# Linear attention with fused router: key tiles handled in pairs, tensor-engine order reshuffled, layer-norm statistics rescheduled

A Trainium2 kernel in raw Bass, reviewed for correctness before it was run.

## The reference

~~~python
import numpy as np
import jax
import jax.numpy as jnp
def _softmax(x, axis=-1):
    return jax.nn.softmax(x, axis=axis)
def _gelu(x):
    return jax.nn.gelu(x, approximate=True)
def _silu(x):
    return jax.nn.silu(x)
def _sigmoid(x):
    return jax.nn.sigmoid(x)
def _layernorm(x, axis=-1, eps=1e-05):
    m = jnp.mean(x, axis=axis, keepdims=True)
    v = jnp.var(x, axis=axis, keepdims=True)
    return (x - m) / jnp.sqrt(v + eps)
def _scatter_add(tgt, idx, src, axis=0):
    return tgt.at[idx].add(src)
def _segment_sum(src, seg, n):
    return jax.ops.segment_sum(src, seg, n)
kernel_name = 'mk_macaron_d2_jaxref_r4_fb6e44'
def setup_inputs(seed: int=0):
    np.random.seed(seed)
    _w = jnp.asarray
    def _L0_attn_setup():
        import jax, jax.numpy as jnp
        import numpy as np
        N_HEAD = 16
        L_PARAM = 2
        def _build_sets(T, Lp):
            sets = []
            L = 2 ** Lp
            while L <= T:
                for i in range(T // L):
                    sets.append((i * L, (i + 1) * L - 1))
                L *= 2
            return np.asarray(sets, dtype=np.int32)
        def _get_slice(x_cum, l_idx, r_idx):
            r = x_cum[:, :, r_idx, :]
            l = x_cum[:, :, l_idx - 1, :] * (l_idx >= 1)[None, None, :, None]
            return r - l
        key = jax.random.key(seed)
        k1, k2, k3 = jax.random.split(key, 3)
        B, T, C = (2, 512, 256)
        x = jax.random.normal(k1, (B, T, C), dtype=jnp.float32)
        W_attn = jax.random.normal(k2, (3 * C, C), dtype=jnp.float32) * 0.02
        W_proj = jax.random.normal(k3, (C, C), dtype=jnp.float32) * 0.02
        return {'x': x, 'W_attn': W_attn, 'W_proj': W_proj}
    _L0_attn_in = _L0_attn_setup()
    def _L0_ffn_setup():
        import jax, jax.numpy as jnp
        import numpy as np
        INT4_QMAX = 7.0
        def simulate_quantize_int4(w):
            scale = jnp.max(jnp.abs(w)) / INT4_QMAX
            q = jnp.clip(jnp.round(w / scale), -8.0, 7.0)
            return q * scale
        key = jax.random.key(seed)
        k_x, k_w, k_bias, k_a, k_b = jax.random.split(key, 5)
        d_in, features, rank = (256, 256, 16)
        x = jax.random.normal(k_x, (4, 2048, d_in), dtype=jnp.float32)
        kernel = jax.random.normal(k_w, (d_in, features), dtype=jnp.float32)
        bias = jax.random.normal(k_bias, (features,), dtype=jnp.float32)
        a = jax.random.normal(k_a, (d_in, rank), dtype=jnp.float32) * (1.0 / np.sqrt(d_in))
        b = jax.random.normal(k_b, (rank, features), dtype=jnp.float32) * 0.01
        return {'x': x, 'kernel': kernel, 'bias': bias, 'a': a, 'b': b}
    _L0_ffn_in = _L0_ffn_setup()
    def _L1_attn_setup():
        import jax, jax.numpy as jnp
        import numpy as np
        DIM = 256
        B, N = (8, 1024)
        EPS = 1e-06
        key = jax.random.key(seed)
        k1, k2, k3, k4 = jax.random.split(key, 4)
        x = jax.random.normal(k1, (B, N, DIM), dtype=jnp.float32)
        s = 1.0 / np.sqrt(DIM)
        W_qkv = jax.random.uniform(k2, (3 * DIM, DIM), jnp.float32, -s, s)
        W_out = jax.random.uniform(k3, (DIM, DIM), jnp.float32, -s, s)
        b_out = jax.random.uniform(k4, (DIM,), jnp.float32, -s, s)
        return {'x': x, 'W_qkv': W_qkv, 'W_out': W_out, 'b_out': b_out}
    _L1_attn_in = _L1_attn_setup()
    def _L1_ffn_setup():
        import jax, jax.numpy as jnp
        import numpy as np
        E, G, TOPK = (32, 16, 2)
        HID, INTER, A_INTER = (256, 512, 128)
        CAP_FACTOR = 1.25
        SCALE = 0.05
        def _stats(x):
            mean = x.mean(-1, keepdims=True)
            std = jnp.std(x, axis=-1, keepdims=True, ddof=1)
            mn = x.min(-1, keepdims=True)
            mx = x.max(-1, keepdims=True)
            l2 = jnp.linalg.norm(x, axis=-1, keepdims=True)
            sp = (jnp.abs(x) < 1e-06).astype(x.dtype).mean(-1, keepdims=True)
            return jnp.concatenate([mean, std, mn, mx, l2, sp], -1)
        key = jax.random.key(seed)
        ks = jax.random.split(key, 8)
        B, N = (4, 256)
        s = lambda k, shape, sc: jax.random.normal(k, shape, jnp.float32) * sc
        return {'x': jax.random.normal(ks[0], (B, N, HID), jnp.float32), 'r1_w': s(ks[1], (HID // 2, HID + 6), 0.02), 'r1_b': jnp.zeros((HID // 2,), jnp.float32), 'r2_w': s(ks[2], (E, HID // 2), 0.02), 'w_up': s(ks[3], (E, 2 * INTER, HID), 0.02), 'w_down': s(ks[4], (E, HID, INTER), 0.02), 'a_up': s(ks[5], (G, 2 * A_INTER, HID), 0.02), 'a_down': s(ks[6], (G, HID, A_INTER), 0.02)}
    _L1_ffn_in = _L1_ffn_setup()
    _d = {'L0_attn_x': _L0_attn_in['x'], 'L0_attn_W_attn': _L0_attn_in['W_attn'], 'L0_attn_W_proj': _L0_attn_in['W_proj'], 'L0_ffn_kernel': _L0_ffn_in['kernel'], 'L0_ffn_bias': _L0_ffn_in['bias'], 'L0_ffn_a': _L0_ffn_in['a'], 'L0_ffn_b': _L0_ffn_in['b'], 'L1_attn_W_qkv': _L1_attn_in['W_qkv'], 'L1_attn_W_out': _L1_attn_in['W_out'], 'L1_attn_b_out': _L1_attn_in['b_out'], 'L1_ffn_r1_w': _L1_ffn_in['r1_w'], 'L1_ffn_r1_b': _L1_ffn_in['r1_b'], 'L1_ffn_r2_w': _L1_ffn_in['r2_w'], 'L1_ffn_w_up': _L1_ffn_in['w_up'], 'L1_ffn_w_down': _L1_ffn_in['w_down'], 'L1_ffn_a_up': _L1_ffn_in['a_up'], 'L1_ffn_a_down': _L1_ffn_in['a_down']}
    _x0 = _d['L0_attn_x']
    _d['L0_attn_x'] = jax.random.normal(jax.random.fold_in(jax.random.key(seed), 1), (4, 1024, 256), dtype=_x0.dtype)
    del _x0
    return _d
def reference(L0_attn_x, L0_attn_W_attn, L0_attn_W_proj, L0_ffn_kernel, L0_ffn_bias, L0_ffn_a, L0_ffn_b, L1_attn_W_qkv, L1_attn_W_out, L1_attn_b_out, L1_ffn_r1_w, L1_ffn_r1_b, L1_ffn_r2_w, L1_ffn_w_up, L1_ffn_w_down, L1_ffn_a_up, L1_ffn_a_down):
    def _L0_attn_ref(x, W_attn, W_proj):
        import jax, jax.numpy as jnp
        import numpy as np
        N_HEAD = 16
        L_PARAM = 2
        def _build_sets(T, Lp):
            sets = []
            L = 2 ** Lp
            while L <= T:
                for i in range(T // L):
                    sets.append((i * L, (i + 1) * L - 1))
                L *= 2
            return np.asarray(sets, dtype=np.int32)
        def _get_slice(x_cum, l_idx, r_idx):
            r = x_cum[:, :, r_idx, :]
            l = x_cum[:, :, l_idx - 1, :] * (l_idx >= 1)[None, None, :, None]
            return r - l
        B, T, C = x.shape
        nh, hs = (N_HEAD, C // N_HEAD)
        scale = 1.0 / np.sqrt(hs).astype(np.float32)
        qkv = x @ W_attn.T
        q, k, v = jnp.split(qkv, 3, axis=2)
        q = q.reshape(B, T, nh, hs).transpose(0, 2, 1, 3)
        k = k.reshape(B, T, nh, hs).transpose(0, 2, 1, 3)
        v = v.reshape(B, T, nh, hs).transpose(0, 2, 1, 3)
        k_cum = jnp.cumsum(k, axis=2)
        v_cum = jnp.cumsum(v, axis=2)
        sets = _build_sets(T, L_PARAM)
        l_idx = jnp.asarray(sets[:, 0])
        r_idx = jnp.asarray(sets[:, 1])
        K = _get_slice(k_cum, l_idx, r_idx)
        V = _get_slice(v_cum, l_idx, r_idx)
        t = jnp.arange(T)
        mask = t[:, None] >= r_idx[None, :]
        att_logits = jnp.einsum('bhtd,bhsd->bhts', q, K) * scale
        att_logits = jnp.where(mask[None, None], att_logits, -jnp.inf)
        Lmin = 2 ** L_PARAM
        tail_len = t % Lmin + 1
        l_tail = t - tail_len + 1
        K_tail = _get_slice(k_cum, l_tail, t)
        V_tail = _get_slice(v_cum, l_tail, t)
        att_tail = jnp.sum(q * K_tail, axis=-1) * scale
        logits = jnp.concatenate([att_logits, att_tail[..., None]], axis=-1)
        att = jax.nn.softmax(logits, axis=-1)
        out = jnp.einsum('bhts,bhsd->bhtd', att[..., :-1], V) + att[..., -1:] * V_tail
        out = out.transpose(0, 2, 1, 3).reshape(B, T, C)
        return out @ W_proj.T
    def _L0_ffn_ref(x, kernel, bias, a, b):
        import jax, jax.numpy as jnp
        import numpy as np
        INT4_QMAX = 7.0
        def simulate_quantize_int4(w):
            scale = jnp.max(jnp.abs(w)) / INT4_QMAX
            q = jnp.clip(jnp.round(w / scale), -8.0, 7.0)
            return q * scale
        w = simulate_quantize_int4(kernel)
        y = jnp.einsum('bsd,df->bsf', x, w) + bias
        lora = jnp.einsum('bsr,rf->bsf', jnp.einsum('bsd,dr->bsr', x, a), b)
        return y + lora
    def _L1_attn_ref(x, W_qkv, W_out, b_out):
        import jax, jax.numpy as jnp
        import numpy as np
        DIM = 256
        B, N = (8, 1024)
        EPS = 1e-06
        qkv = jnp.einsum('bnd,ed->bne', x, W_qkv)
        q, k, v = jnp.split(qkv, 3, axis=-1)
        q = jax.nn.relu(q) + EPS
        k = jax.nn.relu(k) + EPS
        kv = jnp.einsum('bnd,bne->bde', k, v)
        z = 1.0 / (jnp.einsum('bnd,bd->bn', q, k.sum(axis=1)) + EPS)
        attn = jnp.einsum('bnd,bde,bn->bne', q, kv, z)
        return jnp.einsum('bne,fe->bnf', attn, W_out) + b_out
    def _L1_ffn_ref(x, r1_w, r1_b, r2_w, w_up, w_down, a_up, a_down):
        import jax, jax.numpy as jnp
        import numpy as np
        E, G, TOPK = (32, 16, 2)
        HID, INTER, A_INTER = (256, 512, 128)
        CAP_FACTOR = 1.25
        SCALE = 0.05
        def _stats(x):
            mean = x.mean(-1, keepdims=True)
            std = jnp.std(x, axis=-1, keepdims=True, ddof=1)
            mn = x.min(-1, keepdims=True)
            mx = x.max(-1, keepdims=True)
            l2 = jnp.linalg.norm(x, axis=-1, keepdims=True)
            sp = (jnp.abs(x) < 1e-06).astype(x.dtype).mean(-1, keepdims=True)
            return jnp.concatenate([mean, std, mn, mx, l2, sp], -1)
        B, N, C = x.shape
        xf = x.reshape(-1, C)
        T = xf.shape[0]
        cap = int(CAP_FACTOR * T / E)
        ri = jnp.concatenate([xf, _stats(xf)], -1)
        h = jax.nn.gelu(ri @ r1_w.T + r1_b, approximate=False)
        probs = jax.nn.softmax(h @ r2_w.T, -1)
        topp, topi = jax.lax.top_k(probs, TOPK)
        wnorm = topp / topp.sum(-1, keepdims=True)
        eids = jnp.arange(E)
        hit = topi[..., None] == eids
        routed = hit.any(1)
        Wc = jnp.where(hit, wnorm[..., None], 0.0).sum(1)
        score = jnp.where(routed, probs, -jnp.inf)
        idx = jnp.argsort(-score, axis=0)[:cap].T
        valid = jnp.take_along_axis(routed.T, idx, 1)
        w = jnp.take_along_axis(Wc.T, idx, 1) * valid
        xe = xf[idx]
        up = jnp.einsum('eci,eji->ecj', xe, w_up)
        gate, upv = jnp.split(up, 2, axis=-1)
        hact = jax.nn.silu(gate) * upv
        ye = jnp.einsum('ecj,eoj->eco', hact, w_down)
        out = jnp.zeros((T, C), xf.dtype).at[idx.reshape(-1)].add((w[..., None] * ye).reshape(-1, C))
        Wmask = jnp.zeros((T, E), xf.dtype).at[idx, eids[:, None]].add(w)
        gw = SCALE * Wmask.reshape(T, G, E // G).sum(-1)
        aup = jnp.einsum('tc,gjc->tgj', xf, a_up)
        ag, av = jnp.split(aup, 2, axis=-1)
        ah = jax.nn.silu(ag) * av
        ay = jnp.einsum('tgj,goj->tgo', ah, a_down)
        out = out + jnp.einsum('tg,tgo->to', gw, ay)
        return out.reshape(B, N, C)
    x = L0_attn_x
    x = x + 0.5 * _L0_ffn_ref(_layernorm(x, axis=-1), L0_ffn_kernel, L0_ffn_bias, L0_ffn_a, L0_ffn_b)
    x = x + _L0_attn_ref(_layernorm(x, axis=-1), L0_attn_W_attn, L0_attn_W_proj)
    x = x + 0.5 * _L0_ffn_ref(_layernorm(x, axis=-1), L0_ffn_kernel, L0_ffn_bias, L0_ffn_a, L0_ffn_b)
    x = x + 0.5 * _L1_ffn_ref(_layernorm(x, axis=-1), L1_ffn_r1_w, L1_ffn_r1_b, L1_ffn_r2_w, L1_ffn_w_up, L1_ffn_w_down, L1_ffn_a_up, L1_ffn_a_down)
    x = x + _L1_attn_ref(_layernorm(x, axis=-1), L1_attn_W_qkv, L1_attn_W_out, L1_attn_b_out)
    x = x + 0.5 * _L1_ffn_ref(_layernorm(x, axis=-1), L1_ffn_r1_w, L1_ffn_r1_b, L1_ffn_r2_w, L1_ffn_w_up, L1_ffn_w_down, L1_ffn_a_up, L1_ffn_a_down)
    return x
_drawn_inputs = setup_inputs
def setup_inputs(seed=0):
    import zlib
    import numpy as np
    out = dict(_drawn_inputs(seed))
    spreads = {'L1_ffn_r1_b': (0.0, 0.8)}
    factors = {'L0_ffn_a': 8.0,
     'L0_ffn_b': 8.0,
     'L1_attn_W_qkv': 8.0,
     'L1_attn_W_out': 8.0,
     'L1_attn_b_out': 8.0,
     'L1_ffn_r1_w': 8.0,
     'L1_ffn_r2_w': 8.0,
     'L1_ffn_w_up': 8.0,
     'L1_ffn_w_down': 8.0,
     'L1_ffn_a_up': 8.0,
     'L1_ffn_a_down': 8.0}
    for name, (base, spread) in spreads.items():
        noise = np.random.default_rng([zlib.crc32(name.encode()), seed]).standard_normal(out[name].shape)
        drawn = base * np.exp(spread * noise) if base else spread * noise
        out[name] = jnp.asarray(drawn.astype(out[name].dtype))
    for name, factor in factors.items():
        out[name] = (out[name] * factor).astype(out[name].dtype)
    return out
~~~

## The kernel before

This version passed the check below.

Parts that the change does not touch are left out, as marked.

~~~python
import collections
import itertools
from contextlib import ExitStack
import concourse.bass as bass
from concourse import mybir
ALU = mybir.AluOpType
ACT = mybir.ActivationFunctionType
F32 = mybir.dt.float32
BF16 = mybir.dt.bfloat16
I32 = mybir.dt.int32
AX_X = mybir.AxisListType.X
RMAX = bass.bass_isa.ReduceOp.max
P = 128
BATCH, SEQ, C = 4, 1024, 256
TOKENS = BATCH * SEQ
TILES = TOKENS // P
CC = C // P
GT = 4
GROUP = GT * P
GROUPS = TILES // GT
LN_EPS = 1e-5
class Shared:
    pass
class Stage:
    def __init__(self, nc, name):
        self.nc, self.name, self.ctx, self.sems = nc, name, ExitStack(), []
    def sb(self, name, shape, dt=F32):
        return self.ctx.enter_context(self.nc.sbuf_tensor(f"{self.name}_{name}", shape, dt))
    def sem(self, name):
        self.sems.append(self.nc.alloc_semaphore(name=f"{self.name}_{name}"))
# ... lines 31 to 48 left out
def tile_stats(nc, s, tile0):
    for k in range(GT):
        ins = nc.vector.bn_stats(s.stats[:, tile0 + k, :], s.x[:, tile0 + k, :])
    return ins
def mean_and_var(nc, chain, stats, mean, var, tmp):
    m0, m1, v0, v1 = (stats[:, :, i] for i in (1, 4, 2, 5))
    nc.vector.tensor_tensor(mean, m0, m1, ALU.add)
# ... lines 56 to 76 left out
def first_ffn(nc, s, o, w_dram, b_dram, a_dram, lora_b_dram, x_dram):
    st = Stage(nc, "ffn1")
    sb, sem = st.sb, st.sem
    RANK = a_dram.shape[0]
# ... lines 81 to 102 left out
    LORA, SMALL = 6, 7
    ARRIVED = [(0, 1), (1, 1)] + [(g, 2) for g in range(2, GROUPS, 2)]
    VARS = ARRIVED + [(g, 2) for g in range(0, GROUPS, 2)]
    SHIFT_OF = {g: n + 1 for n, (first, many) in enumerate(ARRIVED) for g in range(first, first + many)}
    def tiles_of(g, many):
        return slice(GT * g, GT * (g + many))
    with nc.Block(no_gpsimd_drain=True) as block:
# ... lines 110 to 184 left out
        def _(v):
            chain = Chain(v, dve)
            def stats(g):
                v.wait_ge(x_in[g], 16)
                return tile_stats(nc, s, GT * g)
# ... lines 190 to 258 left out
        def _(pe):
            def turn(g):
                u = u_t[g]
                pe.wait_ge(normed, g + 1)
                pe.wait_ge(taken[u.bank], u.before(0))
                transpose_group(nc, s, u.bank, xn[:, g % 2]).then_inc(full[u.bank], 1)
            def multiply(g):
                u = u_m[g]
                pe.wait_ge(taken[u_t[g].bank], u_t[g].after(0))
                pe.wait_ge(taken[u.bank], u.before(0))
                for k in range(GT):
                    out = s.ps[:, u.bank + k // 2, (k % 2) * C:(k % 2 + 1) * C]
# ... lines 271 to 297 left out
        def _(act):
# ... lines 299 to 307 left out
            def copy(g):
                u = u_t[g]
                act.wait_ge(full[u.bank], u.after(0))
                if g >= 2:
                    act.wait_ge(full[u_m[g - 2].bank], u_m[g - 2].after(0))
                nc.scalar.copy(xnT[:, g % 2], s.ps[:, u.bank:u.bank + 2, :]).then_inc(taken[u.bank], 1)
            norm(0)
            norm(1)
# ... lines 316 to 320 left out
def alloc_shared(nc, s):
    s.x = nc.alloc_sbuf_tensor("x_res", [P, TILES, C], F32)
    s.stats = nc.alloc_sbuf_tensor("x_stats", [P, TILES, 6], F32)
    s.mean = nc.alloc_sbuf_tensor("mean", [P, TILES], F32)
    s.vtmp = nc.alloc_sbuf_tensor("var_tmp", [P, TILES], F32)
    s.veps = nc.alloc_sbuf_tensor("var_eps", [P, TILES], F32)
    s.rstd = nc.alloc_sbuf_tensor("rstd", [P, TILES], F32)
    s.mhalf = nc.alloc_sbuf_tensor("minus_half", [P, TILES], F32)
    s.ident = nc.alloc_sbuf_tensor("ident", [P, P], F32)
    s.identb = nc.alloc_sbuf_tensor("ident_bf16", [P, P], BF16)
    s.ffn_w = nc.alloc_sbuf_tensor("ffn_w", [P, CC, C], F32)
    s.ffn_bias = nc.alloc_sbuf_tensor("ffn_bias", [P, C], F32)
    s.ps = nc.alloc_psum_tensor("psum", [P, 8, 512], F32)
HEADS, HD = 16, 16
QUAD = 4
QUADS = HEADS // QUAD
BT = SEQ // P
BG = SEQ // GROUP
SETS = SEQ // 2
SC = SETS // P
MASKED = -1e30
NPART = 3
Q_PARTS = (0, 0, 1, 0, 2, 1)
K_PARTS = (0, 1, 0, 2, 0, 1)
MROW = len(Q_PARTS) * HD
class Use:
    def __init__(self, bank, n, per):
        self.bank, self.n, self.per = bank, n, per
    def before(self, turn):
        return turn * self.per[self.bank] + self.n + 1
    def after(self, turn):
# ... lines 352 to 368 left out
def alloc_attention(nc):
# ... lines 370 to 379 left out
    o.q_parts = nc.dram_tensor("q_parts", (BATCH, NPART, C, SEQ), BF16, kind="Internal").ap()
    o.k_parts = nc.dram_tensor("k_parts", (BATCH, NPART, C, SETS), BF16, kind="Internal").ap()
    o.v_tails = nc.dram_tensor("v_tails", (BATCH, P, BT, C), F32, kind="Internal").ap()
# ... lines 383 to 396 left out
def attention_front(nc, s, o, wqkv_dram):
# ... lines 398 to 443 left out
    with nc.Block(no_gpsimd_drain=True) as block:
# ... lines 445 to 563 left out
        def _(pe):
            def mm_group(u, pairs):
                pe.wait_ge(taken[u.bank], u.before(0))
                for out, lhsT, rhs in pairs:
                    for c in range(CC):
                        ins = nc.tensor.matmul(out, lhsT(c), rhs(c), start=(c == 0), stop=(c == CC - 1))
                ins.then_inc(full[u.bank], 1)
            def turn(b):
                for g in range(BG):
                    pe.wait_ge(normed, BG * b + g + 1)
                    for c in range(CC):
                        u = u_T[b, g, c]
                        pe.wait_ge(taken[u.bank], u.before(0))
                        for k in range(GT):
                            ins = nc.tensor.transpose(s.ps[:, u.bank, k * P:(k + 1) * P],
                                                      xn[:, GT * g + k, c * P:(c + 1) * P], s.ident[:])
                        ins.then_inc(full[u.bank], 1)
            def batch(b):
# ... lines 582 to 607 left out
                u = u_tl[b]
                pe.wait_ge(taken[u.bank], u.before(0))
                for k in range(BT):
                    for f in range(CC):
# ... lines 612 to 659 left out
def attention_main(nc, s, o, wproj_dram, router_drams):
    st = Stage(nc, "attnm")
    sb, sem = st.sb, st.sem
    RQ, NPROB = 5, 12
    NQ = BATCH * QUADS
# ... lines 665 to 680 left out
    A_TILES = [(0, 1), (2, 3), (4,), (5,), (6,), (7,)]
    B_BLOCKS = [(0, 0, 0), (0, 1, 256), (1, 0, 0), (1, 1, 0), (1, 2, 0), (1, 3, 256)]
    NI = QUAD * len(A_TILES)
# ... lines 684 to 712 left out
    STEPS = list(steps())
# ... lines 714 to 733 left out
    LAST = BATCH - 1
    for k in range(BT):
        u_ot[LAST, k], u_ont[LAST, k], u_out[LAST, k] = banks.use(k % 2), banks.use(2 + k % 2), banks.use(4 + k % 2)
    BLOCKS = [(q, t) for kind, q, h, t in STEPS if kind == "B" and h == 0]
    B_ORDER = {(q, h, t): n for n, (q, h, t) in enumerate((q, h, t) for kind, q, h, t in STEPS if kind == "B")}
# ... lines 739 to 743 left out
    HAT = 16 * (len(K_PARTS) + len(Q_PARTS))
    with nc.Block(no_gpsimd_drain=True) as block:
# ... lines 746 to 870 left out
        def _(pe):
            def scores_a(n, h, t):
                u, r = u_a[n, h, t], n % RQ
                pe.wait_ge(taken[u.bank], u.before(0))
                for i, tile in enumerate(A_TILES[t]):
                    width = (tile // 2 + 1) * P
# ... lines 877 to 882 left out
            def scores_b(n, h, t):
                u, r, (g, j, at) = u_b[n, h, t], n % RQ, B_BLOCKS[t]
                pe.wait_ge(taken[u.bank], u.before(0))
                if j >= 2 * g:
                    nc.tensor.matmul(s.ps[:, u.bank, at:at + 2 * P], s.identb[:], o.mask_st[:], start=True, stop=False,
# ... lines 888 to 891 left out
            def values(n, t):
                g, j, at = B_BLOCKS[t]
                u = u_o[n, g]
                if j == 0:
                    pe.wait_ge(taken[u.bank], u.before(0))
                for h in range(QUAD):
                    i = B_ORDER[n, h, t]
# ... lines 899 to 904 left out
            def turn_m(n):
                pe.wait_ge(m_split, n + 1)
                pe.wait_ge(taken[7], u_m[n].before(0))
                dst = s.ps[0:NPART * QUAD, 7, :].bitcast(BF16)
                for k in range(BT):
                    ins = nc.tensor.transpose(dst[:, k * P:(k + 1) * P], m_part[:, n % 2, k, :], s.identb[:])
                ins.then_inc(full[7], 1)
            def out_turn(b, k):
                u = u_ot[b, k]
                if k == 0:
                    for g in range(BG):
                        made = u_o[QUADS * b + QUADS - 1, g]
                        pe.wait_ge(taken[made.bank], made.after(0))
                pe.wait_ge(taken[u.bank], u.before(0))
                for q in range(QUADS):
                    ins = nc.tensor.transpose(s.ps[:, u.bank, q * P:(q + 1) * P], oT[:, b % 2, q, k * P:(k + 1) * P], s.ident[:])
                ins.then_inc(full[u.bank], 1)
            def on_turn(b, k):
                u = u_ont[b, k]
                pe.wait_ge(on_made, BT * b + k + 1)
                pe.wait_ge(taken[u.bank], u.before(0))
                for c in range(CC):
                    ins = nc.tensor.transpose(s.ps[:, u.bank, c * P:(c + 1) * P], on[:, k % 2, c * P:(c + 1) * P], s.ident[:])
                ins.then_inc(full[u.bank], 1)
            def project(b, k):
                u = u_out[b, k]
                if (b, k) == (0, 0):
                    pe.wait_ge(wp_in, 16)
                pe.wait_ge(taken[u_ont[b, k].bank], u_ont[b, k].after(0))
                pe.wait_ge(taken[u.bank], u.before(0))
                for c in range(CC):
                    ins = nc.tensor.matmul(s.ps[:, u.bank, 0:C], onT[:, k % 2, c, :], wp[:, c, :], start=(c == 0), stop=(c == CC - 1))
# ... lines 937 to 972 left out
        def _(act):
# ... lines 974 to 993 left out
            for kind, n, h, t in STEPS:
                if kind == "B":
                    if h == 0 and blocks >= 3:
# ... lines 997 to 1000 left out
                        else:
                            used += 1
                            act.wait_ge(probs_used, used)
                    u, i, at = u_b[n, h, t], B_ORDER[n, h, t], B_BLOCKS[t][2]
                    act.wait_ge(full[u.bank], u.after(0))
# ... lines 1006 to 1024 left out
EXPERTS, INTER, GROUPS_A, A_INTER = 32, 512, 16, 128
CAP = int(1.25 * TOKENS / EXPERTS)
SLOTS = EXPERTS * CAP
SCALE_A = 0.05
HIDDEN = C // 2
STATS = 5
PAIRS = (INTER + A_INTER) // P
EQ = 4
ST_TILES = EQ * CAP // P
SLOT_TILES = SLOTS // P
ROW = C + 16
SPARE = ST_TILES * P
QUADS_E = EXPERTS // EQ
VALUES = 2
HALF = EXPERTS // 2
PARTS = P // HALF
PT = TILES // PARTS
COLS = PT * P
HIGH = [4 ** k for k in range(6, -1, -1)]
LOW = [4 ** k for k in range(7, -1, -1)]
ROUNDS = len(HIGH) + len(LOW)
FETCH = [(0, 4), (1, 2), (3,)]
TAIL = EQ
SIDE, HOTS = 4, 8
# ... lines 1049 to 1104 left out
def alloc_moe(nc, s):
# ... lines 1106 to 1124 left out
    s.xn_rows = nc.dram_tensor("xn_rows", (TOKENS, ROW), F32, kind="Internal").ap()
    s.x_sum = nc.dram_tensor("x_sum", (TOKENS + SPARE, C), F32, kind="Internal").ap()
# ... lines 1127 to 1423 left out
class RouterFront:
    RING = 3
# ... lines 1426 to 1445 left out
    def store(self, sp, g):
        sp.wait_ge(self.var_made, g + 1)
        sp.dma_start(self.total_view[g], self.s.x[:, GT * g:GT * g + GT, :]).then_inc(self.m.x_kept, 16)
        sp.wait_ge(self.normed, g + 1)
        sp.dma_start(self.rows_view[g], self.xn[:, g % self.RING]).then_inc(self.rows_out[g % self.RING], 16)
    def stored(self, sp):
        for i in range(self.RING):
            sp.wait_ge(self.rows_out[i], 16 * len(range(i, GROUPS, self.RING)))
    def rstd(self, pool, g):
        s, sl = self.s, slice(GT * g, GT * g + GT)
# ... lines 1456 to 1473 left out
    def norm(self, v, g, k):
        s, tile = self.s, GT * g + k
        if k == 0 and g >= self.RING:
            v.wait_ge(self.rows_out[g % self.RING], 16 * (g // self.RING))
            v.wait_ge(self.abs_made, g - self.RING + 1)
            for c in range(CC):
                u = self.u_x[g - self.RING, c]
# ... lines 1481 to 1498 left out
    def absolute(self, act, g):
        act.wait_ge(self.normed, g + 1)
        if g >= 2:
            act.wait_ge(self.counted, g - 1)
        self.nc.scalar.activation(self.size[:, g % 2], self.xn[:, g % self.RING], ACT.Abs).then_inc(self.abs_made, 1)
    def under(self, act, g):
        act.wait_ge(self.abs_made, g + 1)
# ... lines 1506 to 1516 left out
    def copy_x(self, act, g):
        if g >= 2:
            act.wait_ge(self.full[self.u_h[g - 2].bank], self.u_h[g - 2].after(0))
        for c in range(CC):
            u = self.u_x[g, c]
            act.wait_ge(self.full[u.bank], u.after(0))
            self.nc.scalar.copy(self.xnT[:, g % 2, c, :], self.s.ps[:, u.bank, :]).then_inc(self.taken[u.bank], 1)
    def copy_s(self, act, g):
        u = self.u_s[g]
# ... lines 1526 to 1541 left out
    def turn_x(self, pe, g):
        pe.wait_ge(self.normed, g + 1)
        for c in range(CC):
            u = self.u_x[g, c]
            pe.wait_ge(self.taken[u.bank], u.before(0))
            for k in range(GT):
                ins = self.nc.tensor.transpose(self.s.ps[:, u.bank, k * P:(k + 1) * P],
                                               self.xn[:, g % self.RING, k, c * P:(c + 1) * P], self.s.ident[:])
            ins.then_inc(self.full[u.bank], 1)
    def turn_s(self, pe, g):
        u = self.u_s[g]
        pe.wait_ge(self.stat_made, g + 1)
        pe.wait_ge(self.taken[u.bank], u.before(0))
        for k in range(GT):
            ins = self.nc.tensor.transpose(self.s.ps[0:STATS, u.bank, k * P:(k + 1) * P], self.stat[:, g % 3, k, :], self.s.ident[:])
        ins.then_inc(self.full[u.bank], 1)
    def hidden(self, pe, g):
        u, s = self.u_h[g], self.s
        for before in (self.u_x[g, 0], self.u_x[g, 1], self.u_s[g]):
            pe.wait_ge(self.taken[before.bank], before.after(0))
        pe.wait_ge(self.taken[u.bank], u.before(0))
        for c in range(CC):
            self.nc.tensor.matmul(s.ps[:, u.bank, :], s.r1[:, c, :], self.xnT[:, g % 2, c, :], start=(c == 0), stop=False)
        self.nc.tensor.matmul(s.ps[:, u.bank, :], s.r1s[:], self.statT[:, g % 2], start=False, stop=True).then_inc(self.full[u.bank], 1)
    def logits(self, pe, g):
        u, s = self.u_l[g], self.s
        pe.wait_ge(self.taken[self.u_h[g].bank], self.u_h[g].after(0))
        pe.wait_ge(self.taken[u.bank], u.before(0))
        for k in range(GT):
            ins = self.nc.tensor.matmul(s.ps[:, u.bank, k * EXPERTS:(k + 1) * EXPERTS], self.hT[:, g % 2, k * P:(k + 1) * P],
# ... lines 1572 to 1579 left out
class Picks:
    STEPS = 11
# ... lines 1582 to 1618 left out
PICKED = slice(0, TILES - 2 * GT)
def ffn_router(nc, s, name, m):
# ... lines 1621 to 1630 left out
    PARTLY = slice(0, 2 * GT), slice(2 * GT, TILES)
    ORDER = []
# ... lines 1633 to 1644 left out
    with nc.Block(no_gpsimd_drain=True) as block:
# ... lines 1646 to 1706 left out
        def _(pe):
            def turn(g):
                u = u_t[g]
                pe.wait_ge(normed, g + 1)
                pe.wait_ge(taken[u.bank], u.before(0))
                transpose_group(nc, s, u.bank, xn[:, g % 2]).then_inc(full[u.bank], 1)
            def multiply(g):
                u = u_m[g]
                pe.wait_ge(taken[u_t[g].bank], u_t[g].after(0))
                pe.wait_ge(taken[u.bank], u.before(0))
                for k in range(GT):
                    for c in range(CC):
# ... lines 1719 to 1736 left out
        def _(act):
# ... lines 1738 to 1746 left out
            def copy(g):
                u = u_t[g]
                act.wait_ge(full[u.bank], u.after(0))
                if g >= 2:
                    act.wait_ge(full[u_m[g - 2].bank], u_m[g - 2].after(0))
                nc.scalar.copy(xnT[:, g % 2], s.ps[:, u.bank:u.bank + 2, :]).then_inc(taken[u.bank], 1)
            for i in range(-3, GROUPS + 5):
                if 0 <= i - 4 < GROUPS:
# ... lines 1755 to 1897 left out
def experts(nc, s, st, m, y):
# ... lines 1899 to 1902 left out
    QE = EQ * CAP
    TURNS = EXPERTS // (2 * EQ)
# ... lines 1905 to 1908 left out
    HELD = [0, 1, 2, 3, 4, 0, 1, 2]
# ... lines 1910 to 1915 left out
    ORDER = []
    for n in range(2 * EQ):
# ... lines 1918 to 1927 left out
        if n % EQ == EQ - 1:
            ORDER += [("tails", n // EQ, None)]
        ORDER += [("down", n, None)]
    u_up, u_down, u_x, u_tails, ring, pairs = {}, {}, {}, {}, 0, 0
    for what, n, i in ORDER:
        if what == "up":
            u_up[n, i] = banks.use(pairs % 4)
# ... lines 1935 to 1943 left out
    X_OF = [next(i for i, tiles in enumerate(FETCH) if k in tiles) for k in range(EQ)]
    def ahead(t, order):
        out = []
        for step in order:
            if step[:2] == ("x", 0):
                if t == 0:
                    out.append((t,) + step)
                continue
            out.append((t,) + step)
            if step[:2] == ("tails", 1) and t + 1 < TURNS:
                out.append((t + 1, "x", 0, 0))
            if step[:2] == ("down", 2 * EQ - 1) and t + 1 < TURNS:
                out += [(t + 1, "x", 0, i) for i in range(1, len(FETCH))]
        return out
    late = m.choices[1]
    STEPS = [("halves", None), ("counts", 0)]
# ... lines 1960 to 1963 left out
    def with_steps():
        orders, at = [], 0
        for t in range(TURNS // 2):
            order = []
            for what, n, i in ORDER:
                order.append((what, n, i))
                searching = at < len(STEPS) and STEPS[at][0] in ("halves", "decide")
                if what == "up" and i in (0, 3) or what == "down" and not searching:
                    take = 2 if searching or at < len(STEPS) and STEPS[at][0] == "position" else 1
                    order += [("choose",) + step for step in STEPS[at:at + take]]
                    at += take
            orders.append(order)
        assert at >= len(STEPS), (at, len(STEPS))
        return orders
    ORDERS = [ahead(t, order) for t, order in enumerate(with_steps() + [ORDER] * (TURNS - TURNS // 2))]
    def sync(sp):
# ... lines 1980 to 1982 left out
        def turn(t, last):
# ... lines 1984 to 1989 left out
            def next_up(n):
                if n < 2 * EQ and not (last and n >= EQ):
                    sp.wait_ge(full[u_up[n, INTER // P - 1].bank], up[n])
                    m.load_up(sp, t * 2 * EQ + n + EQ, n % EQ)
# ... lines 1994 to 1996 left out
            for q in range(2):
                if last and q == 1:
                    break
                first = 0 if q == 0 else EQ + 2
# ... lines 2001 to 2003 left out
                for k in range(EQ):
                    m.load_down(sp, t * 2 * EQ + EQ * q + EQ + k, k)
                    if k % 2 == 0:
                        m.load_a_down(sp, t * EQ + (q + 1) * EQ // 2 + k // 2, k // 2)
                    if q == 0 and k % 2:
                        next_up(EQ + k // 2)
        for t in range(TURNS):
# ... lines 2011 to 2067 left out
    def tensor(pe):
        def turn_x(t, q, i):
            u, tiles = u_x[q, i], FETCH[i]
            pe.wait_ge(x_in[q][i], 16 * len(tiles) * t + 16 * len(tiles))
            pe.wait_ge(taken[u.bank], u.before(t))
            for k, tile in enumerate(tiles):
                for c in range(CC):
# ... lines 2075 to 2077 left out
        def up(t, n, i):
# ... lines 2079 to 2085 left out
            u = u_up[n, i]
            pe.wait_ge(taken[u.bank], u.before(t))
            for half in range(2):
                for c in range(CC):
# ... lines 2090 to 2098 left out
        def down(t, n):
            q, k, u = n // EQ, n % EQ, u_down[n]
            pe.wait_ge(down_in[k], 32 * t + 16 * q + 16)
            pe.wait_ge(a_down_in[k // 2], 32 * t + 16 * q + 16)
            pe.wait_ge(taken[u.bank], u.before(t))
            for i in range(PAIRS):
                pe.wait_ge(taken[u_up[n, i].bank], u_up[n, i].after(t))
# ... lines 2106 to 2108 left out
        def tails(t, q):
            u = u_tails[q]
            pe.wait_ge(down_in[EQ - 1], 32 * t + 16 * q + 16)
            pe.wait_ge(a_down_in[EQ // 2 - 1], 32 * t + 16 * q + 16)
            pe.wait_ge(taken[u.bank], u.before(t))
            for i in range(PAIRS):
                last = u_up[EQ * q + EQ - 1, i]
# ... lines 2116 to 2121 left out
        def choose(step, k):
            if step == "decide":
                late.total(pe, k, False)
            elif step == "scan" and k == 0:
                late.offsets(pe)
            elif step == "position" and k == 0:
                late.turn_places(pe)
            elif step == "hots" and k > 0:
                late.table(pe, k - 1)
            elif step == "table":
# ... lines 2132 to 2268 left out
ATTN_EPS = 1e-6
def linear_router(nc, s, name, m, wqk_dram, wv_dram, wout_dram, bout_dram):
    st = Stage(nc, name)
    sb, sem = st.sb, st.sem
    RING = 4
    w = sb("w", [P, CC, 4 * C])
    wq, wk, wv, wo = (w[:, :, i * C:(i + 1) * C] for i in range(4))
    wvo = sb("wvo", [P, CC, C])
    bias = sb("bias", [P, C])
    xn = sb("xn", [P, BT, C + 1])
    xnT = sb("xnT", [P, CC, SEQ])
    k_row = sb("k_row", [P, RING, C])
    kv = sb("kv", [P, CC, C + 1])
    kvT = sb("kvT", [P, CC, C])
    kvw = sb("kvw", [P, CC, C + 1])
    qT = sb("qT", [P, CC, SEQ])
    z = sb("z", [P, 2])
    r = RouterFront(nc, st, s, m)
    banks = Banks(st)
    r.bind(banks)
    full, taken = banks.full, banks.taken
    w_in, vo_in, var_made, rstd_made, dve, ones_made = (
        sem(n) for n in ("w_in", "vo_in", "var_made", "rstd_made", "dve", "ones_made"))
    normed, biased, used = (sem(n) for n in ("normed", "biased", "used"))
    x_in = [sem(f"x_in{g}") for g in range(GROUPS)]
    x_view = s.x_sum[0:TOKENS].rearrange("(g k p) c -> g p k c", k=GT, p=P)
    ORDER = []
    for b in range(BATCH + 1):
        r0, r1 = BG * (b - 1), BG * (b - 1) + 1
        if b < BATCH:
            ORDER += [("turn", b, 0), ("turn", b, 1)]
            for k in range(BT):
                ORDER.append(("kv", b, k))
                if k >= 1:
                    ORDER.append(("sum", b, k - 1))
                if k == 6 and b >= 1:
                    ORDER.append(("turn_x", r0, None))
            ORDER += [("sum", b, BT - 1), ("q", b, 0), ("turn_kv", b, None)]
            if b >= 1:
                ORDER.append(("turn_x", r1, None))
            ORDER += [("q", b, 1), ("kvw", b, None)]
            for k in range(BT):
                ORDER.append(("out", b, k))
                if b >= 1:
                    ORDER += {2: [("turn_s", r0, None), ("hidden", r0, None)],
                              5: [("turn_s", r1, None), ("hidden", r1, None), ("logits", r0, None)],
                              7: [("logits", r1, None)]}.get(k, [])
            if b == BATCH - 1:
                ORDER.insert(len(ORDER) - 1, ("turn_x", r0 + BG, None))
        else:
            ORDER += [("turn_s", r0, None), ("turn_x", r1, None), ("hidden", r0, None),
                      ("turn_s", r1, None), ("logits", r0, None), ("hidden", r1, None), ("logits", r1, None)]
    u_T, u_kv, u_acc, u_q, u_turn, u_kvw, u_out, ring = {}, {}, {}, {}, {}, {}, {}, itertools.count()
    def use():
        return banks.use(next(ring) % 6)
    u_vo = banks.use(6)
    for what, b, k in ORDER:
        if what == "turn":
            for c in range(CC):
                u_T[b, k, c] = use()
        elif what == "kv":
            u_kv[b, k] = use()
        elif what == "sum":
            if k == 0:
                for d in range(CC):
                    u_acc[b, d] = banks.use(6 + d)
        elif what == "q":
            for f in range(CC):
                u_q[b, k, f] = use()
        elif what == "turn_kv":
            u_turn[b] = use()
        elif what == "kvw":
            u_kvw[b] = use()
        elif what == "out":
            u_out[b, k] = use()
        else:
            r.plan(what, b, use)
    with nc.Block(no_gpsimd_drain=True) as block:
        @block.sync
        def _(sp):
            banks.start(sp)
            for g in range(GROUPS):
                sp.dma_start(s.x[:, GT * g:GT * g + GT, :], x_view[g]).then_inc(x_in[g], 16)
                if g == 1:
                    sp.dma_start(wv, wv_dram.rearrange("(k p) c -> p k c", p=P)).then_inc(vo_in, 16)
                    sp.dma_start(wo, wout_dram.rearrange("(k p) f -> p k f", p=P)).then_inc(vo_in, 16)
                    sp.dma_start(w[:, :, 0:2 * C], wqk_dram.rearrange("(k p) f -> p k f", p=P)).then_inc(w_in, 16)
                    sp.dma_start(bias[:], bout_dram.rearrange("(o c) -> o c", o=1).broadcast_to([P, C])).then_inc(w_in, 16)
            for g in range(GROUPS):
# ... lines 2358 to 2379 left out
                    for g in range(BG * (b - 1), BG * b):
                        r.root(pool, g)
                if b + 1 < BATCH:
                    add_bias(b + 1)
                if b + 2 < BATCH:
                    rstd(b + 2)
        @block.vector
        def _(v):
            chain = Chain(v, dve)
            def stats(b):
                for g in range(BG * b, BG * b + BG):
                    v.wait_ge(x_in[g], 16)
                    ins = tile_stats(nc, s, GT * g)
                chain.link(ins)
                sl = slice(BT * b, BT * b + BT)
                mean_and_var(nc, chain, s.stats[:, sl], s.mean[:, sl], s.veps[:, sl], s.vtmp[:, sl])
                nc.vector.tensor_scalar(s.veps[:, sl], s.veps[:, sl], LN_EPS, None, ALU.add).then_inc(var_made, 1)
            def norm(b, g):
                if g == 0:
                    v.wait_ge(rstd_made, b + 1)
                normalize(nc, s, xn[:, g * GT:(g + 1) * GT, 0:C], b * BT + g * GT).then_inc(normed, 1)
            def above_zero(u, out, src):
                v.wait_ge(full[u.bank], u.after(0))
                return nc.vector.tensor_scalar(out, src, 0.0, ATTN_EPS, ALU.max, ALU.add)
            def keys(b, k):
                u = u_kv[b, k]
                if BT * b + k >= RING:
                    v.wait_ge(used, BT * b + k - RING + 1)
                above_zero(u, k_row[:, k % RING, :], s.ps[:, u.bank, 0:C]).then_inc(taken[u.bank], 1)
            def queries(b, g):
                for f in range(CC):
                    u = u_q[b, g, f]
                    above_zero(u, qT[:, f, g * GROUP:(g + 1) * GROUP], s.ps[:, u.bank, :]).then_inc(taken[u.bank], 1)
            def update(b, k):
                u = u_out[b, k]
                v.wait_ge(full[u.bank], u.after(0))
                if k == 0:
                    v.wait_ge(biased, b + 1)
                at = z[:, k % 2:k % 2 + 1]
                chain.link(nc.vector.tensor_scalar(at, s.ps[:, u.bank, C:C + 1], ATTN_EPS, None, ALU.add))
                chain.link(nc.vector.reciprocal(at, at))
                xk = s.x[:, BT * b + k, :]
                nc.vector.scalar_tensor_tensor(out=xk, in0=s.ps[:, u.bank, 0:C], scalar=at, in1=xk,
                                               op0=ALU.mult, op1=ALU.add).then_inc(taken[u.bank], 1)
                v.wait_ge(taken[u.bank], u.after(0))
                return nc.vector.bn_stats(s.stats[:, BT * b + k, :], xk)
            early = Picks(nc, s, m, chain, slice(0, 4 * GT))
            late = Picks(nc, s, m, chain, slice(4 * GT, PICKED.stop))
            stats(0)
            norm(0, 0)
            norm(0, 1)
            stats(1)
            for b in range(BATCH):
                r0, r1 = BG * (b - 1), BG * (b - 1) + 1
                for k in range(BT):
                    keys(b, k)
                    if b >= 1:
                        g = r0 + k // GT
                        if k % GT == 0:
                            r.moments(v, chain, g)
                        r.norm(v, g, k % GT)
                    if b == BATCH - 1:
                        if k == 0:
                            v.wait_ge(taken[r.u_l[3].bank], r.u_l[3].after(0))
                        early.step(k)
                if b >= 1:
                    r.extremes(v, r0)
                queries(b, 0)
                if b + 1 < BATCH:
                    norm(b + 1, 0)
                if b >= 1:
                    r.extremes(v, r1)
                queries(b, 1)
                if b + 1 < BATCH:
                    norm(b + 1, 1)
                if b >= 1:
                    r.finish(v, r0)
                for k in range(BT):
                    ins = update(b, k)
                    if k % GT == GT - 1:
                        chain.link(ins)
                        r.var(chain, BG * b + k // GT)
                    if k == 2 and b >= 1:
                        r.finish(v, r1)
                    if b == BATCH - 1 and BT + k < Picks.STEPS:
                        early.step(BT + k)
                    if k == GT and b == BATCH - 1:
                        r.moments(v, chain, GROUPS - 2)
                        for i in range(GT):
                            r.norm(v, GROUPS - 2, i)
                if b + 2 < BATCH:
                    stats(b + 2)
            r.extremes(v, GROUPS - 2)
            r.moments(v, chain, GROUPS - 1)
            for k in range(GT):
                r.norm(v, GROUPS - 1, k)
            r.finish(v, GROUPS - 2)
            r.extremes(v, GROUPS - 1)
            r.finish(v, GROUPS - 1)
            v.wait_ge(taken[r.u_l[GROUPS - 3].bank], r.u_l[GROUPS - 3].after(0))
            for n in range(Picks.STEPS):
                late.step(n)
        @block.tensor
        def _(pe):
            def project(u, out, pairs):
                pe.wait_ge(taken[u.bank], u.before(0))
                for c, (lhsT, rhs) in enumerate(pairs):
                    ins = nc.tensor.matmul(out, lhsT, rhs, start=(c == 0), stop=(c == CC - 1))
                return ins
            def turn(b, g):
                pe.wait_ge(normed, BG * b + g + 1)
                for c in range(CC):
                    u = u_T[b, g, c]
                    pe.wait_ge(taken[u.bank], u.before(0))
                    for k in range(GT):
                        ins = nc.tensor.transpose(s.ps[:, u.bank, k * P:(k + 1) * P],
                                                  xn[:, g * GT + k, c * P:(c + 1) * P], s.ident[:])
                    ins.then_inc(full[u.bank], 1)
            def fold_out():
                pe.wait_ge(vo_in, 32)
                for c in range(CC):
                    ins = project(u_vo, s.ps[:, u_vo.bank, c * C:(c + 1) * C],
                                  [(wv[:, e, c * P:(c + 1) * P], wo[:, e, :]) for e in range(CC)])
                ins.then_inc(full[u_vo.bank], 1)
            def keys(b, k):
                u = u_kv[b, k]
                if k % GT == 0:
                    for c in range(CC):
                        at = u_T[b, k // GT, c]
                        pe.wait_ge(taken[at.bank], at.after(0))
                project(u, s.ps[:, u.bank, 0:C], [(xnT[:, c, k * P:(k + 1) * P], wk[:, c, :])
                                                  for c in range(CC)]).then_inc(full[u.bank], 1)
            def accumulate(b, k):
                pe.wait_ge(taken[u_kv[b, k].bank], u_kv[b, k].after(0))
                for d in range(CC):
                    u = u_acc[b, d]
                    if k == 0:
                        pe.wait_ge(taken[u.bank], u.before(0))
                    ins = nc.tensor.matmul(s.ps[:, u.bank, 0:C + 1], k_row[:, k % RING, d * P:(d + 1) * P],
                                           xn[:, k, :], start=(k == 0), stop=(k == BT - 1))
                    if k == BT - 1:
                        ins.then_inc(full[u.bank], 1)
                if k < BT - 1:
                    ins.then_inc(used, 1)
                else:
                    pe.sem_inc(used, 1)
            def queries(b, g):
                for f in range(CC):
                    u = u_q[b, g, f]
                    project(u, s.ps[:, u.bank, :], [(wq[:, c, f * P:(f + 1) * P], xnT[:, c, g * GROUP:(g + 1) * GROUP])
                                                    for c in range(CC)]).then_inc(full[u.bank], 1)
            def turn_kv(b):
                u = u_turn[b]
                for d in range(CC):
                    pe.wait_ge(taken[u_acc[b, d].bank], u_acc[b, d].after(0))
                pe.wait_ge(taken[u.bank], u.before(0))
                for e in range(CC):
                    for d in range(CC):
                        ins = nc.tensor.transpose(s.ps[:, u.bank, e * C + d * P:e * C + (d + 1) * P],
                                                  kv[:, d, e * P:(e + 1) * P], s.ident[:])
                ins.then_inc(full[u.bank], 1)
            def multiply_out(b):
# ... lines 2542 to 2544 left out
                for d in range(CC):
                    ins = project(u, s.ps[:, u.bank, d * C:(d + 1) * C],
                                  [(kvT[:, e, d * P:(d + 1) * P], wvo[:, e, :]) for e in range(CC)])
                ins.then_inc(full[u.bank], 1)
            def output(b, k):
# ... lines 2550 to 2552 left out
                if k % GT == 0:
                    for f in range(CC):
                        at = u_q[b, k // GT, f]
                        pe.wait_ge(taken[at.bank], at.after(0))
                project(u, s.ps[:, u.bank, 0:C + 1], [(qT[:, d, k * P:(k + 1) * P], kvw[:, d, :])
                                                      for d in range(CC)]).then_inc(full[u.bank], 1)
            fold_out()
            pe.wait_ge(w_in, 32)
            pe.wait_ge(ones_made, 1)
            for what, b, k in ORDER:
                if what == "turn":
                    turn(b, k)
                elif what == "kv":
                    keys(b, k)
                elif what == "sum":
                    accumulate(b, k)
                elif what == "q":
                    queries(b, k)
                elif what == "turn_kv":
                    turn_kv(b)
                elif what == "kvw":
                    multiply_out(b)
# ... lines 2575 to 2585 left out
        def _(act):
# ... lines 2587 to 2590 left out
            for b in range(BATCH):
                r0, r1 = BG * (b - 1), BG * (b - 1) + 1
                for g in range(BG):
                    for c in range(CC):
                        u = u_T[b, g, c]
                        evac(u, xnT[:, c, g * GROUP:(g + 1) * GROUP], s.ps[:, u.bank, :]).then_inc(taken[u.bank], 1)
                for k in range(BT):
                    if b >= 1:
# ... lines 2599 to 2662 left out
def kernel(L0_attn_x, L0_attn_W_attn, L0_attn_W_proj, L0_ffn_kernel, L0_ffn_bias, L0_ffn_a, L0_ffn_b, L1_attn_W_qkv,
# ... lines 2664 to 2687 left out
    for name, a in laid_out.items():
        arrays[f"in_{name}"] = np.ascontiguousarray(a)
        tensors[name] = nc.dram_tensor(f"in_{name}", a.shape, F32, kind="ExternalInput").ap()
    out = nc.dram_tensor("out", (TOKENS + SPARE, C), F32, kind="ExternalOutput").ap()
# ... lines 2692 to 2695 left out
~~~

## The change

The change halves the number of Vector instructions and PSUM uses in the key phase of `linear_router`. Two key tiles are projected into the two halves of one bank and pass through the ReLU-plus-epsilon step as one 512-column instruction. The tensor order issues the sums in pairs and puts the first query projection ahead of the last two sums, so the tensor engine has work while the Vector engine finishes the last keys. The statistics of a later batch move from the end of the update phase into the key phase, where the Vector engine now has room.

~~~diff
--- before.py
+++ after.py
@@ -2296,15 +2296,15 @@
     for b in range(BATCH + 1):
         r0, r1 = BG * (b - 1), BG * (b - 1) + 1
         if b < BATCH:
             ORDER += [("turn", b, 0), ("turn", b, 1)]
-            for k in range(BT):
+            for k in range(0, BT, 2):
                 ORDER.append(("kv", b, k))
-                if k >= 1:
-                    ORDER.append(("sum", b, k - 1))
-                if k == 6 and b >= 1:
+                if k == BT - 2 and b >= 1:
                     ORDER.append(("turn_x", r0, None))
-            ORDER += [("sum", b, BT - 1), ("q", b, 0), ("turn_kv", b, None)]
+                if k >= 2:
+                    ORDER += [("sum", b, k - 2), ("sum", b, k - 1)]
+            ORDER += [("q", b, 0), ("sum", b, BT - 2), ("sum", b, BT - 1), ("turn_kv", b, None)]
             if b >= 1:
                 ORDER.append(("turn_x", r1, None))
             ORDER += [("q", b, 1), ("kvw", b, None)]
             for k in range(BT):
@@ -2326,9 +2326,9 @@
         if what == "turn":
             for c in range(CC):
                 u_T[b, k, c] = use()
         elif what == "kv":
-            u_kv[b, k] = use()
+            u_kv[b, k] = u_kv[b, k + 1] = use()
         elif what == "sum":
             if k == 0:
                 for d in range(CC):
                     u_acc[b, d] = banks.use(6 + d)
@@ -2403,10 +2403,11 @@
                 return nc.vector.tensor_scalar(out, src, 0.0, ATTN_EPS, ALU.max, ALU.add)
             def keys(b, k):
                 u = u_kv[b, k]
                 if BT * b + k >= RING:
-                    v.wait_ge(used, BT * b + k - RING + 1)
-                above_zero(u, k_row[:, k % RING, :], s.ps[:, u.bank, 0:C]).then_inc(taken[u.bank], 1)
+                    v.wait_ge(used, BT * b + k - RING + 2)
+                at = k % RING
+                above_zero(u, k_row[:, at:at + 2, :].rearrange("p k c -> p (k c)"), s.ps[:, u.bank, :]).then_inc(taken[u.bank], 1)
             def queries(b, g):
                 for f in range(CC):
                     u = u_q[b, g, f]
                     above_zero(u, qT[:, f, g * GROUP:(g + 1) * GROUP], s.ps[:, u.bank, :]).then_inc(taken[u.bank], 1)
@@ -2431,9 +2432,10 @@
             stats(1)
             for b in range(BATCH):
                 r0, r1 = BG * (b - 1), BG * (b - 1) + 1
                 for k in range(BT):
-                    keys(b, k)
+                    if k % 2 == 0:
+                        keys(b, k)
                     if b >= 1:
                         g = r0 + k // GT
                         if k % GT == 0:
                             r.moments(v, chain, g)
@@ -2441,8 +2443,10 @@
                     if b == BATCH - 1:
                         if k == 0:
                             v.wait_ge(taken[r.u_l[3].bank], r.u_l[3].after(0))
                         early.step(k)
+                    if k == 3 and 1 <= b < BATCH - 1:
+                        stats(b + 1)
                 if b >= 1:
                     r.extremes(v, r0)
                 queries(b, 0)
                 if b + 1 < BATCH:
@@ -2466,10 +2470,8 @@
                     if k == GT and b == BATCH - 1:
                         r.moments(v, chain, GROUPS - 2)
                         for i in range(GT):
                             r.norm(v, GROUPS - 2, i)
-                if b + 2 < BATCH:
-                    stats(b + 2)
             r.extremes(v, GROUPS - 2)
             r.moments(v, chain, GROUPS - 1)
             for k in range(GT):
                 r.norm(v, GROUPS - 1, k)
@@ -2506,10 +2508,14 @@
                 if k % GT == 0:
                     for c in range(CC):
                         at = u_T[b, k // GT, c]
                         pe.wait_ge(taken[at.bank], at.after(0))
-                project(u, s.ps[:, u.bank, 0:C], [(xnT[:, c, k * P:(k + 1) * P], wk[:, c, :])
-                                                  for c in range(CC)]).then_inc(full[u.bank], 1)
+                pe.wait_ge(taken[u.bank], u.before(0))
+                for i in range(2):
+                    for c in range(CC):
+                        ins = nc.tensor.matmul(s.ps[:, u.bank, i * C:(i + 1) * C], xnT[:, c, (k + i) * P:(k + i + 1) * P],
+                                               wk[:, c, :], start=(c == 0), stop=(c == CC - 1))
+                ins.then_inc(full[u.bank], 1)
             def accumulate(b, k):
                 pe.wait_ge(taken[u_kv[b, k].bank], u_kv[b, k].after(0))
                 for d in range(CC):
                     u = u_acc[b, d]
~~~

## The check

The check is the build for the chip, then a run in the instruction-level simulator with its race detector on. The run must end, and the outputs must be finite and agree with the reference within bounds. The ways it can end:

A. it passes
B. a data race: two accesses to the same memory (SBUF, PSUM or DRAM) that nothing orders, a PSUM bank conflict among them
C. a semaphore race: a wait that different increments can meet, or an increment or clear that is not ordered with a wait and can change what the wait sees
D. deadlock or hang: instructions wait on each other for ever, whether the build finds the cycle, the simulator stops, or the run times out
E. NaN or inf turns up in an output or on the way
F. wrong values: finite, but they differ from the reference by more than the check allows
G. a read of memory that was never written or still holds another tile's data, or an access out of bounds
H. the build refuses the kernel: no space, an operand or instruction that the hardware rules do not allow, or a check of the builder such as low-precision accumulation
I. the chip stops the program with an error

## The review, before the run

**Statistics against the Pool program (least trusted).** The Pool loop is unchanged. Iteration b ends with `add_bias(b + 1)` and then `if b + 2 < BATCH: rstd(b + 2)`. `norm(b, g)` waits for `rstd_made` at b + 1, so `rstd(b)` must itself wait for `var_made` at b + 1. `stats(b)` is what raises `var_made`.

Before the change, `stats(2)` ran at the end of Vector batch 0, so `rstd(2)` in Pool iteration 0 was soon released. Now `if k == 3 and 1 <= b < BATCH - 1: stats(b + 1)` puts `stats(2)` inside Vector batch 1. It follows `r.moments(v, chain, 0)` and `r.norm(v, 0, 0..3)`.

Those router calls need the second layer norm's reciprocal root, made by `RouterFront.rstd(pool, g)` on the same Pool queue. Its call lies in left-out lines, but its place can be bounded:
- It needs `r.var` from the update phase of the previous Vector batch.
- That phase follows `r.finish` of the groups before, which needs their `r.root`.
- In the Pool body, `r.root` is followed only by `add_bias(b + 1)` and `rstd(b + 2)`. The router's `rstd` for the next groups can therefore only sit at the top of the next iteration, after `rstd(b + 2)`.

With numbers:
- Pool iteration 0 stops in `rstd(2)`, waiting for `var_made >= 3`. Only `stats(0)` and `stats(1)` have run, so it holds 2.
- Vector batch 1 at k = 0 issues `keys(1, 0)`, then waits in `r.moments` or `r.norm` for group 0's reciprocal root.
- Pool would make that root only after `rstd(2)`. `stats(2)` would run only after the router norm.

Neither engine can move. If group 0 were special-cased, the same cycle returns with `rstd(3)` and group 2 in batch 2.

**k_row ring.** `keys` writes slots 0–1 or 2–3. It waits for `used >= BT * b + k - RING + 2`: 2 at k = 4 (sums 0 and 1), 4 at k = 6, 6 at the next batch's k = 0, and 8 at its k = 2. There is still one increment per sum, so the counts match.

**Paired bank.** One use serves both k and k + 1. There is one `full` increment after four matmuls and one `taken` increment from `keys`. Both `accumulate` calls wait on the same `after(0)`. The second `start` clears written bits over the bank but not the finished first half (the Trainium skill, PSUM page). Both halves fill exactly 512 fp32.

**xn reuse.** `norm(b + 1, 0)` overwrites tiles 0–3 after `queries(b, 0)`. The PE issues q0 after sums 0–5, so those reads are done. `norm(b + 1, 1)` follows `queries(b, 1)`, which the PE issues after sum 7. Moving q0 ahead of sums 6 and 7 is therefore safe.

**xnT.** Key tiles k and k + 1 lie in the same group of four, so the `k % GT == 0` wait covers both.

**Bank ring of six.** For b >= 1 the uses run T 0–3, kv 4–7, x 8–9, q0 10–11, turn_kv 12, x 13–14, q1 15–16, kvw 17. q0 needs kv0 and kv2 taken, turn_kv needs kv4, the second x pair needs kv6 and the first x tile, and q1 needs the second x tile and the first half of q0. None needs a consumer that sits behind its own producer. From q0 on, the sequence is only shifted by four uses.

**turn_x.** It needs `normed` for r0, which Vector gives at k = 3, before `keys(b, 4)`. That is consistent with its new place after kv6.

**Shapes.** `k_row[:, at:at + 2, :]` is contiguous, so the merge to 512 columns is plain and matches `s.ps[:, u.bank, :]`.

**Numerics and addresses.** The arithmetic is the same per element. Of `s.stats`, `s.mean`, `s.veps` and `s.vtmp`, `stats(b + 1)` touches only its own batch's tiles.

Chances: A 8%, B 3%, C 2%, D 83%, E 0.5%, F 1.5%, G 1%, H 0.7%, I 0.3%.

Forecast: D.

## The result

The version deadlocked.

~~~text
DeadlockException: Deadlock detected!
simulate(): machine quiescent with 68 timeline(s) still parked — deadlock:
  core 0 I-14331: parked on SemWait { wait: SyncWait { sync_type: semaphore, id: 117, ant_name: Some("lin_r_normed"), wait_mode: sem_ge_imm, wait_value: Some(1), wait_reg: None }, receive_overhead_ns: 0 }
  core 0 I-14376: parked on SemWait { wait: SyncWait { sync_type: semaphore, id: 143, ant_name: Some("lin_var_made"), wait_mode: sem_ge_imm, wait_value: Some(3), wait_reg: None }, receive_overhead_ns: 35 }
  core 0 I-14378: parked on DeviceAcquire { device: Engine { engine: Pool, component: WAIT_STAGE }, role: OTHER, parts: DeviceParts { mask: 65535, mode: 0 } }
  core 0 I-14380: parked on DeviceAcquire { device: Engine { engine: Pool, component: WAIT_STAGE }, role: OTHER, parts: DeviceParts { mask: 65535, mode: 0 } }
  core 0 I-14382: parked on DeviceAcquire { device: Engine { engine: Pool, component: WAIT_STAGE }, role: OTHER, parts: DeviceParts { mask: 65535, mode: 0 } }
  core 0 I-14384: parked on DeviceAcquire { device: Engine { engine: Pool, component: WAIT_STAGE }, role: OTHER, parts: DeviceParts { mask: 65535, mode: 0 } }
  core 0 I-14386: parked on DeviceAcquire { device: Engine { engine: Pool, component: WAIT_STAGE }, role: OTHER, parts: DeviceParts { mask: 65535, mode: 0 } }
  core 0 I-14388: parked on DeviceAcquire { device: Engine { engine: Pool, component: WAIT_STAGE }, role: OTHER, parts: DeviceParts { mask: 65535, mode: 0 } }
  core 0 I-14390: parked on DeviceAcquire { device: Engine { engine: Pool, component: WAIT_STAGE }, role: OTHER, parts: DeviceParts { mask: 65535, mode: 0 } }
  core 0 I-14392: parked on DeviceAcquire { device: Engine { engine: Pool, component: WAIT_STAGE }, role: OTHER, parts: DeviceParts { mask: 65535, mode: 0 } }
  core 0 I-14400: parked on DeviceAcquire { device: Engine { engine: Pool, component: ISSUE_QUEUE }, role: OTHER, parts: DeviceParts { mask: 65535, mode: 0 } }
  core 0 I-14590: parked on SemWait { wait: SyncWait { sync_type: semaphore, id: 114, ant_name: Some("lin_r_rstd"), wait_mode: sem_ge_imm, wait_value: Some(1), wait_reg: None }, receive_overhead_ns: 7 }
  core 0 I-14591: parked on DeviceAcquire { device: Engine { engine: DVE, component: WAIT_STAGE }, role: OTHER, parts: DeviceParts { mask: 65535, mode: 0 } }
  core 0 I-14593: parked on DeviceAcquire { device: Engine { engine: DVE, component: WAIT_STAGE }, role: OTHER, parts: DeviceParts { mask: 65535, mode: 0 } }
  core 0 I-14595: parked on DeviceAcquire { devi
~~~

## The repair

A later version passed the same check. Against the failing version:

~~~diff
--- before.py
+++ after.py
@@ -2373,22 +2373,22 @@
             pool.wait_ge(w_in, 32)
             add_bias(0)
             rstd(1)
             for b in range(BATCH + 1):
                 if b >= 1:
                     for g in range(BG * (b - 1), BG * b):
                         r.rstd(pool, g)
                     for g in range(BG * (b - 1), BG * b):
                         r.root(pool, g)
+                if 1 <= b < BATCH - 1:
+                    rstd(b + 1)
                 if b + 1 < BATCH:
                     add_bias(b + 1)
-                if b + 2 < BATCH:
-                    rstd(b + 2)
         @block.vector
         def _(v):
             chain = Chain(v, dve)
             def stats(b):
                 for g in range(BG * b, BG * b + BG):
                     v.wait_ge(x_in[g], 16)
                     ins = tile_stats(nc, s, GT * g)
                 chain.link(ins)
                 sl = slice(BT * b, BT * b + BT)
~~~

## Why

The fault is a cycle between the Pool and Vector programs of `linear_router`. It was made by moving the call that raises `var_made` while the call that waits for it stayed where it was.

**Pool, in code order.** The repair diff shows the failing loop in full. Iteration 0 skips the `if b >= 1` part, then runs `add_bias(1)` and, under `if b + 2 < BATCH:`, `rstd(2)`. Iteration 1 starts with `r.rstd(pool, g)` for groups 0 and 1. So `rstd(2)` stands before `r.rstd(pool, 0)`.

**Vector, in code order.** `stats(0)` and `stats(1)` run before the batch loop, and each ends in `.then_inc(var_made, 1)`, which gives 2. In batch 0 the router calls `r.moments` and `r.norm` are skipped by `if b >= 1:`. In batch 1 they start at k = 0 with group 0. The new `stats(2)` stands under `if k == 3 and 1 <= b < BATCH - 1:`, so it comes after them.

**Who waits for whom.**
- Pool's `rstd(2)` needs `var_made` at 3, which only `stats(2)` can bring. The tool shows I-14376 parked on `lin_var_made` with `wait_value: Some(3)`, and later instructions queued on Pool's `WAIT_STAGE`.
- Vector, in batch 1 at k = 0, needs group 0's reciprocal root. I-14590 is parked on `lin_r_rstd` at 1, with I-14591 behind it on the DVE `WAIT_STAGE`. That root is made by `r.rstd(pool, 0)`, which stands behind `rstd(2)` on Pool. `stats(2)` stands behind the Vector wait.

The old code had `stats(b + 2)` at the end of Vector batch b. `stats(2)` then ran in batch 0, where `r.moments` and `r.norm` are not called, and Pool went on to iteration 1.

I-14331, parked on `lin_r_normed` at 1, is a victim. `store`, `absolute` and `turn_x` all wait for that value when g is 0, and group 0 is never normalised. The message does not say which of them it is.

**The repair.** It deletes `if b + 2 < BATCH:` with `rstd(b + 2)` and adds `if 1 <= b < BATCH - 1:` with `rstd(b + 1)` after the router loops. With `BATCH` 4, the old form called `rstd(2)` and `rstd(3)` in iterations 0 and 1. The new form calls them in iterations 1 and 2, matching the Vector batches that now run `stats(2)` and `stats(3)`. In iteration 1 Pool makes the router's roots first, Vector passes k = 0 and reaches `stats(2)`, and `rstd(2)` is then released.

This is a cure. No wait is removed, and `norm` still waits for `rstd_made`.

The repair leaves the paired keys, the shared `u_kv` use, the new `ORDER`, the `used` threshold and the paired matmuls as they were, and that version passed. They have nothing to do with the fault.

**Not settled.** The bodies of `rstd`, `add_bias`, `r.rstd`, `r.root` and `r.moments` are not shown, so the link from `r.rstd(pool, 0)` to `lin_r_rstd` rests on names and counts. The new `rstd(b + 1)` also stands before `add_bias(b + 1)`. Whether the other order would pass is not run. Calling `stats(b + 1)` before the first `r.moments` of batch b would also break the cycle by the code order shown; that is not run either.

## On a chip

It would very probably hang on a chip as well, since both engines work through their queues in order and each wait can be met only by an instruction queued behind the other wait. This rests on the code and on the Trainium skill, whose "Debugging Trainium Hangs" page lists an unsatisfiable set of semaphore waits as a cause of kernel hangs; no chip run is shown.

## The review in hindsight

The review was right, and the deciding step was to set the unmoved Pool call against the moved Vector call and count: "Only `stats(0)` and `stats(1)` have run, so it holds 2." It named both parked waits of the cycle, `var_made >= 3` on Pool and group 0's reciprocal root on Vector.

It also had to place `r.rstd`, whose call was left out. It bounded the place from what it took `r.var`, `r.finish` and `r.root` to need, and the repair diff shows the call at the top of the `if b >= 1` part, as concluded.

One step was firmer in wording than its ground. "That phase follows `r.finish` of the groups before, which needs their `r.root`" depends on a body that is not printed, and batch 0 has no earlier `r.finish` at all. The review covered that gap by noting that the cycle would return with `rstd(3)` and group 2.

Its clearing of the `k_row` ring, the paired bank, the `xn` reuse and the six-bank ring agrees with the repaired run, which kept those lines and passed.

## What to carry to other kernels

When a change moves a call that raises a semaphore later in one engine's program, find every wait on that semaphore in the other engines and list what stands behind each wait. If one of those waits needs the moved call's increment, and the moved call now follows a wait that only an instruction behind that first wait can meet, the two engines lock, even though every count still adds up. If the waiter is moved to match, check that it also lands behind the producer it was holding up, and check the loop bounds of both: here the repair put `rstd(2)` and `rstd(3)` in iterations 1 and 2, behind `r.rstd`, to match `stats(2)` and `stats(3)` in batches 1 and 2.
